# A change to a kernel

A Trainium2 kernel in raw Bass. Each change is traced through the code before it is run; then its result is given, and at the end why.

## The inputs

From the reference program:

~~~python
kernel_name = 'mk_conv_preact_d1_conv_nhwc256_5f45c2'
_drawn_inputs = setup_inputs
def setup_inputs(seed: int = 0):
    np.random.seed(seed)
    _w = jnp.asarray
    def _rec_inputs():
        import jax
        import jax.numpy as jnp
        _gk = jax.random.key(seed)
        x = -8.268e-05 + 0.9999 * jax.random.normal(jax.random.fold_in(_gk, 1), (16, 112, 112, 256), jnp.float32)
        return x
    x = _rec_inputs()
    def _L0_conv_setup():
        import jax, jax.numpy as jnp
        import numpy as np
        @jax.custom_vjp
        def ste_sign(x):
            return jnp.where(x >= 0, jnp.ones((), x.dtype), -jnp.ones((), x.dtype))
        def _ste_fwd(x):
            return (ste_sign(x), x)
        def _ste_bwd(x, g):
            return (g * (jnp.abs(x) <= 1).astype(g.dtype),)
        ste_sign.defvjp(_ste_fwd, _ste_bwd)
        key = jax.random.key(seed)
        k1, k2 = jax.random.split(key)
        x = jax.random.normal(k1, (16, 112, 112, 256), dtype=jnp.float32)
        kernel = jax.random.normal(k2, (3, 3, 256, 1), dtype=jnp.float32) * 0.1
        return {'x': x, 'kernel': kernel}
    _L0_conv_all = _L0_conv_setup()
    _L0_conv_in = {k: v for k, v in _L0_conv_all.items() if k in ('kernel', )}
    del _L0_conv_all
    return {
        "x": x,
        "L0_conv_kernel": _L0_conv_in["kernel"],
    }
def setup_inputs(seed=0):
    import zlib
    import numpy as np
    out = dict(_drawn_inputs(seed))
    spreads = {}
    factors = {}
    for name, (base, spread) in spreads.items():
        noise = np.random.default_rng([zlib.crc32(name.encode()), seed]).standard_normal(out[name].shape)
        drawn = base * np.exp(spread * noise) if base else spread * noise
        out[name] = jnp.asarray(drawn.astype(out[name].dtype))
    for name, factor in factors.items():
        out[name] = (out[name] * factor).astype(out[name].dtype)
    return out
~~~

## The kernel

This version passes the check below.

~~~python
from contextlib import ExitStack
import concourse.bass as bass
from concourse import mybir
F32 = mybir.dt.float32
FP8 = mybir.dt.float8e4
U8 = mybir.dt.uint8
U32 = mybir.dt.uint32
ALU = mybir.AluOpType
ACT = mybir.ActivationFunctionType
IMAGES, H, W, C = 16, 112, 112, 256
TAPS = 3
GC = 8
QC = 4
QUADS = GC // QC
HALVES = 2
HC = C // HALVES
GROUPS = HC // GC
SIDES = 2
SW = W // SIDES
CHUNKS = 4
CW = W // CHUNKS
PAIR = 2
PAIRS = GROUPS // PAIR
PC = PAIR * GC
HALF_STEPS = SIDES * PAIRS
STEPS = HALVES * HALF_STEPS
SUMS = SIDES * HALVES * GROUPS
MEANS = HALVES * PAIRS
LEAD = 2
SIGN_BUFS = 4
SIGN_BYTES = PC * (SW + 1)
CONV_BUFS = 3
MATS = TAPS * GC
FULL = 128
GROUP_BYTES = MATS * H + FULL - H
PERIOD = 4
FIRST = 1
def conv_preact(nc: bass.Bass, x: bass.AP, kern: bass.AP, out: bass.AP):
    kern_rows = kern.rearrange("a b c m -> a (b c m)")
    x_rows = x.rearrange("b h w c -> (b h) w c")
    out_rows = out.rearrange("b h w c -> (b h) w c")
    TC = TAPS * C
    with ExitStack() as ctx:
        def sb(name, shape, dt):
            return ctx.enter_context(nc.sbuf_tensor(name, shape, dt))
        def sem(name):
            return ctx.enter_context(nc.semaphore(name))
        pixels = sb("pixels", [FULL, SIDES, SW + 1, 3, HC], F32)
        bands = sb("bands", [H, GROUPS * GROUP_BYTES], FP8)
        pattern = sb("pattern", [H, C // GC, MATS, PERIOD], FP8)
        signs = sb("signs", [H, SIGN_BUFS, SIGN_BYTES], FP8)
        sums = sb("sums", [H, SIDES, HALVES, GROUPS], F32)
        means = sb("means", [H, HALVES, GROUPS], F32)
        unread = sb("unread", [H, 2, SW, GC], U8)
        averager = sb("averager", [H, H], F32)
        in_band = sb("in_band", [H, H], F32)
        mask = sb("mask", [H, H], U8)
        conv = [ctx.enter_context(nc.psum_tensor(f"conv{i}", [FULL, GC * FULL], F32))
                for i in range(CONV_BUFS)]
        averages = [ctx.enter_context(nc.psum_tensor(f"averages{q}", [H, 512], F32))
                    for q in range(2)]
        loaded = [sem(f"loaded{s}") for s in range(SIDES)]
        first_stored = [sem(f"first_stored{j}") for j in range(CHUNKS)]
        second_stored = [sem(f"second_stored{j}") for j in range(CHUNKS)]
        taps_cleared = sem("taps_cleared")
        taps_loaded = sem("taps_loaded")
        averager_ready = sem("averager_ready")
        mask_step = sem("mask_step")
        pads_ready = sem("pads_ready")
        pattern_step = sem("pattern_step")
        bands_ready = sem("bands_ready")
        edge_saved = sem("edge_saved")
        sums_ready = sem("sums_ready")
        averages_ready = sem("averages_ready")
        means_ready = sem("means_ready")
        signs_ready = sem("signs_ready")
        conv_ready = sem("conv_ready")
        added = sem("added")
        taps = bands[:, 0:PERIOD * TC * 4].bitcast(F32).rearrange("p (x j) -> p x j", x=PERIOD)
        band_words = bands[:, :].bitcast(U32).rearrange("p (g n) -> p g n", g=GROUPS)
        pattern_words = pattern[:, :, :, :].rearrange("p g m b -> p g (m b)").bitcast(U32)
        mask_words = mask[:, :].bitcast(U32)
        PW = PERIOD // 4
        def second(odd):
            return 0 if odd else 2
        def side_signs(s):
            return signs[:, s % SIGN_BUFS, :].rearrange("p (q w c) -> p q w c", q=PC // QC, c=QC)
        def columns(side):
            return slice(side, side + SW)
        def place(half, odd):
            return FIRST if half == 0 else second(odd)
        block = ctx.enter_context(nc.Block())
        @block.sync
        def _(sp):
            def chunk(j):
                side = j // 2
                return side, slice(side + j % 2 * CW, side + (j % 2 + 1) * CW)
            def load(i, j):
                rows = H
                side, cols = chunk(j)
                low = 0 if i % 2 else 1
                sp.dma_start(pixels[0:rows, side, cols, low:low + 2, :],
                             x_rows[i * H:i * H + rows, j * CW:(j + 1) * CW, :].rearrange(
                                 "r w (t c) -> r w t c", t=HALVES)).then_inc(loaded[side], 16)
            def store(i, j, at, half, stored):
                side, cols = chunk(j)
                sp.dma_start(out_rows[i * H:(i + 1) * H, j * CW:(j + 1) * CW,
                                      half * HC:(half + 1) * HC],
                             pixels[0:H, side, cols, at, :]).then_inc(stored[j], 16)
            def store_second(i):
                sp.wait_ge(added, STEPS * (i + 1))
                for j in range(CHUNKS):
                    store(i, j, second(i % 2), 1 - i % 2, second_stored)
            load(0, 0)
            sp.wait_ge(taps_cleared, 2)
            for r in range(PERIOD):
                rows = taps[r:H:PERIOD, :, :]
                for dh_hi, dh_lo in (((0, 0), (1, 2)) if r == PERIOD - 1 else
                                     ((0, 1), (2, 2)) if r == 0 else ((0, 2),)):
                    places = range((r + 1 - dh_lo) % PERIOD, (r + 1 - dh_hi) % PERIOD + 1)
                    src = kern_rows[dh_lo:(dh_hi - 1 if dh_hi else None):-1, :]
                    sp.dma_start(rows[:, places[0]:places[-1] + 1, :],
                                 src.unsqueeze(0).to_broadcast([H // PERIOD, len(places), TC])
                                 ).then_inc(taps_loaded, 16)
            for j in range(1, CHUNKS):
                load(0, j)
            for i in range(IMAGES):
                if i:
                    store_second(i - 1)
                for side in range(SIDES):
                    sp.wait_ge(added, STEPS * i + PAIRS * (side + 1))
                    here = range(side * 2, side * 2 + 2)
                    for j in here:
                        store(i, j, FIRST, i % 2, first_stored)
                    if i + 1 < IMAGES:
                        for j in here:
                            sp.wait_ge(first_stored[j], 16 * (i + 1))
                            if i:
                                sp.wait_ge(second_stored[j], 16 * i)
                            load(i + 1, j)
            store_second(IMAGES - 1)
            for j in range(CHUNKS):
                sp.wait_ge(first_stored[j], 16 * IMAGES)
                sp.wait_ge(second_stored[j], 16 * IMAGES)
        @block.gpsimd
        def _(pool):
            nc.gpsimd.memset(taps[:, 0:PERIOD // 2, :], 0.0).then_inc(taps_cleared, 1)
            nc.gpsimd.memset(averager[:, :], 1.0 / (H * W * GC)).then_inc(averager_ready, 1)
            nc.gpsimd.memset(in_band[:, :], 255.0).then_inc(mask_step, 1)
            pool.wait_ge(mask_step, 1)
            nc.gpsimd.affine_select(out=in_band[:, :], in_=in_band[:, :], compare_op=ALU.is_ge,
                                    fill=0.0, base=1, pattern=[[1, H]],
                                    channel_multiplier=-1).then_inc(mask_step, 1)
            pool.wait_ge(mask_step, 2)
            nc.gpsimd.affine_select(out=in_band[:, :], in_=in_band[:, :], compare_op=ALU.is_ge,
                                    fill=0.0, base=1, pattern=[[-1, H]],
                                    channel_multiplier=1).then_inc(mask_step, 1)
            pool.wait_ge(mask_step, 3)
            nc.gpsimd.tensor_copy(mask[:, :], in_band[:, :]).then_inc(mask_step, 1)
        @block.scalar
        def _(act):
            def side_sums(i, side, k, at, after_first):
                for g in range(GROUPS):
                    n = k * GROUPS + g
                    if after_first or n >= 2:
                        act.wait_ge(sums_ready, i * SUMS + n - 1)
                    nc.scalar.activation(unread[:, g % 2, :, :],
                                         pixels[0:H, side, columns(side), at,
                                                g * GC:(g + 1) * GC],
                                         ACT.Copy,
                                         accum_out=sums[:, side, k % HALVES, g:g + 1]
                                         ).then_inc(sums_ready, 1)
                    if side == SIDES - 1 and g % PAIR == PAIR - 1:
                        half, q = k % HALVES, g // PAIR
                        act.wait_ge(averages_ready, i * MEANS + half * PAIRS + q + 1)
                        nc.scalar.copy(means[:, half, q * PAIR:(q + 1) * PAIR],
                                       averages[q % 2][:, 0:PAIR]).then_inc(means_ready, 1)
            def image(i, odd, after_first=True):
                both = slice(0, 2) if odd else slice(1, 3)
                act.wait_ge(loaded[0], 16 * 2 * (i + 1))
                if after_first:
                    act.wait_ge(signs_ready, (i - 1) * STEPS + HALF_STEPS)
                nc.scalar.copy(pixels[0:H, 1, 0, both, :],
                               pixels[0:H, 0, SW - 1, both, :]).then_inc(edge_saved, 1)
                side_sums(i, 0, 0, FIRST, after_first)
                side_sums(i, 0, 1, second(odd), after_first)
                act.wait_ge(loaded[1], 16 * 2 * (i + 1))
                nc.scalar.copy(pixels[0:H, 0, SW, both, :],
                               pixels[0:H, 1, 1, both, :]).then_inc(edge_saved, 1)
                side_sums(i, 1, 2, FIRST, after_first)
                if after_first:
                    act.wait_ge(signs_ready, i * STEPS)
                side_sums(i, 1, 3, second(odd), after_first)
            image(0, False, after_first=False)
            image(1, True)
            with act.Fori(1, IMAGES // 2) as r:
                for odd in range(2):
                    image(r * 2 + odd, odd)
        @block.tensor
        def _(pe):
            pe.wait_ge(averager_ready, 1)
            pe.wait_ge(pads_ready, 1)
            def pair_averages(i, half, q):
                pe.wait_ge(sums_ready, i * SUMS + (HALVES + half) * GROUPS + PAIR * (q + 1))
                for side in range(SIDES):
                    average = nc.tensor.matmul(averages[q % 2][:, 0:PAIR], averager[:, :],
                                               sums[:, side, half, q * PAIR:(q + 1) * PAIR],
                                               start=side == 0, stop=side == SIDES - 1)
                average.then_inc(averages_ready, 1)
            def channel(sums_to, moving, g, c, side):
                for dw in (1, 0, 2):
                    at = g * GROUP_BYTES + (dw * GC + c) * H
                    lo = max(0, 1 - dw - side)
                    hi = min(SW, SW + 2 - dw - side)
                    off = dw - 1 + side
                    product = nc.tensor.matmul(sums_to[:, lo:hi], bands[:, at:at + FULL],
                                               moving[:, lo + off:hi + off],
                                               start=dw == 1, stop=dw == 2)
                return product
            def step(i, s, after_first):
                half, side, q = s // HALF_STEPS, s // PAIRS % SIDES, s % PAIRS
                if half and side == 0:
                    pe.wait_ge(bands_ready, GROUPS * (i + 1) + PAIR * (q + 1))
                elif s < PAIRS and not after_first:
                    pe.wait_ge(bands_ready, PAIR * (q + 1))
                pe.wait_ge(signs_ready, i * STEPS + s + 1)
                if s >= CONV_BUFS:
                    pe.wait_ge(added, i * STEPS + s + 1 - CONV_BUFS)
                elif after_first:
                    pe.wait_ge(added, i * STEPS)
                pe.nop(nofuse=True)
                sums_to = conv[s % CONV_BUFS][:, :].rearrange("p (c w) -> p c w", c=PC)
                for c in range(PC):
                    product = channel(sums_to[:, c, :], side_signs(s)[:, c // QC, :, c % QC],
                                      q * PAIR + c // GC, c % GC, side)
                product.then_inc(conv_ready, 1)
            def image(i, after_first=True):
                pair_averages(i, 0, 0)
                pair_averages(i, 0, 1)
                for s in range(STEPS):
                    step(i, s, after_first)
                    if s + 2 < PAIRS:
                        pair_averages(i, 0, s + 2)
                    elif PAIRS <= s < HALF_STEPS:
                        pair_averages(i, 1, s - PAIRS)
            image(0, after_first=False)
            image(1)
            with pe.Fori(1, IMAGES // 2) as r:
                for odd in range(2):
                    image(r * 2 + odd)
        @block.vector
        def _(dve):
            nc.vector.memset(taps[:, PERIOD // 2:, :], 0.0).then_inc(taps_cleared, 1)
            dve.wait_ge(taps_loaded, 16 * (PERIOD + 2))
            nc.vector.tensor_scalar(taps[:, :, :], taps[:, :, :], 0.0, 4.0,
                                    ALU.is_ge, ALU.mult).then_inc(pattern_step, 1)
            dve.wait_ge(pattern_step, 1)
            for dw in range(TAPS):
                nc.vector.tensor_scalar(
                    pattern[:, :, dw * GC:(dw + 1) * GC, :],
                    taps[:, :, dw * C:(dw + 1) * C].rearrange("p x (g c) -> p g c x", c=GC),
                    2.0, None, ALU.subtract, saturate=False).then_inc(pattern_step, 1)
            dve.wait_ge(pattern_step, 1 + TAPS)
            pads = band_words[:, :, MATS * H // 4:]
            nc.vector.memset(pads, 0).then_inc(pads_ready, 1)
            dve.wait_ge(mask_step, 4)
            def build(half, g):
                dst = band_words[:, g, 0:MATS * H // 4].rearrange("p (m a b) -> p m a b",
                                                                  m=MATS, b=PW)
                src = pattern_words[:, half * GROUPS + g, :].rearrange("p (m b) -> p m b", b=PW)
                src = src.unsqueeze(2).to_broadcast([H, MATS, H // PERIOD, PW])
                msk = mask_words.rearrange("p (a b) -> p a b", b=PW)
                msk = msk.unsqueeze(1).to_broadcast([H, MATS, H // PERIOD, PW])
                nc.vector.tensor_tensor(dst, msk, src, ALU.bitwise_and).then_inc(bands_ready, 1)
            def sign(i, s, odd):
                half, side, q = s // HALF_STEPS, s // PAIRS % SIDES, s % PAIRS
                if side == 0:
                    dve.wait_ge(means_ready, i * MEANS + half * PAIRS + q + 1)
                    dve.nop(nofuse=True)
                for k in range(PAIR):
                    g = q * PAIR + k
                    src = pixels[0:H, side, :, place(half, odd), g * GC:(g + 1) * GC]
                    compared = nc.vector.tensor_scalar(
                        side_signs(s)[:, k * QUADS:(k + 1) * QUADS, :, :],
                        src.rearrange("p w (q c) -> p q w c", c=QC),
                        means[:, half, g:g + 1], 0.5, ALU.is_ge, ALU.subtract, saturate=False)
                compared.then_inc(signs_ready, 1)
            def add(i, s, odd):
                half, side, q = s // HALF_STEPS, s // PAIRS % SIDES, s % PAIRS
                dve.wait_ge(conv_ready, i * STEPS + s + 1)
                here = pixels[0:H, side, columns(side), place(half, odd), q * PC:(q + 1) * PC]
                result = conv[s % CONV_BUFS][0:H, :].rearrange("p (c w) -> p w c", c=PC)
                nc.vector.tensor_tensor(here, here, result[:, 0:SW, :],
                                        ALU.add).then_inc(added, 1)
            def image(i, odd):
                dve.wait_ge(edge_saved, SIDES * (i + 1))
                for s in range(LEAD):
                    sign(i, s, odd)
                for s in range(STEPS):
                    if s + LEAD < STEPS:
                        sign(i, s + LEAD, odd)
                    ahead = s + 1 - HALF_STEPS
                    if s == HALF_STEPS:
                        for g in range(PAIR):
                            build(1 - odd, g)
                    if 0 < ahead < PAIRS:
                        for g in range(ahead * PAIR, (ahead + 1) * PAIR):
                            build(1 - odd, g)
                    add(i, s, odd)
            for g in range(GROUPS):
                build(0, g)
            for i in range(2):
                image(i, i)
            with dve.Fori(1, IMAGES // 2) as r:
                for odd in range(2):
                    image(r * 2 + odd, odd)
def kernel(x, L0_conv_kernel):
    import numpy as np
    import concourse.bacc as bacc
    from concourse.bass_utils import run_bass_kernel_spmd
    nc = bacc.Bacc("TRN2", target_bir_lowering=False, num_devices=1, dynamic_dma_scratch_size=1024)
    arrays = {"x_dram": np.ascontiguousarray(x), "kern_dram": np.ascontiguousarray(L0_conv_kernel)}
    ins = [nc.dram_tensor(n, a.shape, mybir.dt.from_np(a.dtype), kind="ExternalInput").ap()
           for n, a in arrays.items()]
    out = nc.dram_tensor("out_dram", x.shape, F32, kind="ExternalOutput").ap()
    conv_preact(nc, *ins, out)
    r = run_bass_kernel_spmd(nc, [arrays], core_ids=[0])
    return r.results[0]["out_dram"]
~~~

## The check

Each version is built for the chip and then run in the instruction-level simulator with its race detector on. The run must end, and the outputs must be finite and agree with the reference within bounds. A version can fail by a data race, a semaphore race, a deadlock, NaN or inf, wrong values, a read of memory that it has not written, or a refusal by the build. The simulator fills memory that was never written with NaN and refuses most reads of bytes that still belong to an earlier tile.

## Change 1, to the kernel above

~~~diff
--- before.py
+++ after.py
@@ -5,6 +5,7 @@
 FP8 = mybir.dt.float8e4
 U8 = mybir.dt.uint8
 U32 = mybir.dt.uint32
+I32 = mybir.dt.int32
 ALU = mybir.AluOpType
 ACT = mybir.ActivationFunctionType
 IMAGES, H, W, C = 16, 112, 112, 256
@@ -13,55 +14,57 @@
 QC = 4
 QUADS = GC // QC
 HALVES = 2
-HC = C // HALVES
-GROUPS = HC // GC
+GROUPS = C // GC
+HALF_GROUPS = GROUPS // HALVES
 SIDES = 2
 SW = W // SIDES
-CHUNKS = 4
-CW = W // CHUNKS
+SLOTS = 3
+PIECES = 8
+CW = SW // PIECES
+STORE_LEAD = 3
 PAIR = 2
 PAIRS = GROUPS // PAIR
+HALF_PAIRS = PAIRS // HALVES
 PC = PAIR * GC
-HALF_STEPS = SIDES * PAIRS
-STEPS = HALVES * HALF_STEPS
-SUMS = SIDES * HALVES * GROUPS
-MEANS = HALVES * PAIRS
+STEPS = SIDES * PAIRS
+SUMS = SIDES * GROUPS
 LEAD = 2
-SIGN_BUFS = 4
+SIGN_BUFS = 3
 SIGN_BYTES = PC * (SW + 1)
 CONV_BUFS = 3
 MATS = TAPS * GC
 FULL = 128
 GROUP_BYTES = MATS * H + FULL - H
-PERIOD = 4
-FIRST = 1
+PERIOD = 8
+ROUND = 3
 def conv_preact(nc: bass.Bass, x: bass.AP, kern: bass.AP, out: bass.AP):
     kern_rows = kern.rearrange("a b c m -> a (b c m)")
     x_rows = x.rearrange("b h w c -> (b h) w c")
     out_rows = out.rearrange("b h w c -> (b h) w c")
     TC = TAPS * C
+    LOAD_ROWS = FULL
     with ExitStack() as ctx:
         def sb(name, shape, dt):
             return ctx.enter_context(nc.sbuf_tensor(name, shape, dt))
         def sem(name):
             return ctx.enter_context(nc.semaphore(name))
-        pixels = sb("pixels", [FULL, SIDES, SW + 1, 3, HC], F32)
-        bands = sb("bands", [H, GROUPS * GROUP_BYTES], FP8)
-        pattern = sb("pattern", [H, C // GC, MATS, PERIOD], FP8)
+        slots = sb("slots", [FULL, SLOTS, SW + 1, C], F32)
+        bands = sb("bands", [H, HALF_GROUPS * GROUP_BYTES], FP8)
+        pattern = sb("pattern", [H, GROUPS, MATS, PERIOD], FP8)
         signs = sb("signs", [H, SIGN_BUFS, SIGN_BYTES], FP8)
-        sums = sb("sums", [H, SIDES, HALVES, GROUPS], F32)
-        means = sb("means", [H, HALVES, GROUPS], F32)
-        unread = sb("unread", [H, 2, SW, GC], U8)
-        averager = sb("averager", [H, H], F32)
-        in_band = sb("in_band", [H, H], F32)
-        mask = sb("mask", [H, H], U8)
+        sums = sb("sums", [H, SIDES, GROUPS], F32)
+        unread = sb("unread", [H, SW, GC], U8)
+        averager = sb("averager", [H, 1], F32)
+        word_mask = sb("word_mask", [H, H // 4], I32)
         conv = [ctx.enter_context(nc.psum_tensor(f"conv{i}", [FULL, GC * FULL], F32))
                 for i in range(CONV_BUFS)]
-        averages = [ctx.enter_context(nc.psum_tensor(f"averages{q}", [H, 512], F32))
-                    for q in range(2)]
-        loaded = [sem(f"loaded{s}") for s in range(SIDES)]
-        first_stored = [sem(f"first_stored{j}") for j in range(CHUNKS)]
-        second_stored = [sem(f"second_stored{j}") for j in range(CHUNKS)]
+        averages = ctx.enter_context(nc.psum_tensor("averages", [H, 512], F32))
+        unread_too = ctx.enter_context(nc.psum_tensor("unread_too", [H, 512], F32))
+        means = sums[:, 1, :]
+        left_loaded = [sem(f"left_loaded{j}") for j in range(ROUND)]
+        edge_loaded = sem("edge_loaded")
+        right_loaded = sem("right_loaded")
+        stored = [[sem(f"stored{s}_{k}") for k in range(PIECES)] for s in range(SIDES)]
         taps_cleared = sem("taps_cleared")
         taps_loaded = sem("taps_loaded")
         averager_ready = sem("averager_ready")
@@ -69,49 +72,62 @@
         pads_ready = sem("pads_ready")
         pattern_step = sem("pattern_step")
         bands_ready = sem("bands_ready")
-        edge_saved = sem("edge_saved")
+        edges_saved = sem("edges_saved")
         sums_ready = sem("sums_ready")
         averages_ready = sem("averages_ready")
         means_ready = sem("means_ready")
         signs_ready = sem("signs_ready")
         conv_ready = sem("conv_ready")
         added = sem("added")
-        taps = bands[:, 0:PERIOD * TC * 4].bitcast(F32).rearrange("p (x j) -> p x j", x=PERIOD)
-        band_words = bands[:, :].bitcast(U32).rearrange("p (g n) -> p g n", g=GROUPS)
-        pattern_words = pattern[:, :, :, :].rearrange("p g m b -> p g (m b)").bitcast(U32)
-        mask_words = mask[:, :].bitcast(U32)
+        TAP_BYTES = PERIOD * TC * 4
+        taps = bands[:, 0:TAP_BYTES].bitcast(F32).rearrange("p (x j) -> p x j", x=PERIOD)
+        spare_bytes = 4 * (H + H // 4 + PERIOD)
+        spare = bands[:, TAP_BYTES:TAP_BYTES + spare_bytes].bitcast(F32)
+        place_mask = bands[:, TAP_BYTES + spare_bytes:TAP_BYTES + spare_bytes + PERIOD].bitcast(U8)
+        in_band, in_word, in_place = (spare[:, 0:H], spare[:, H:H + H // 4],
+                                      spare[:, H + H // 4:])
+        band_words = bands[:, :].bitcast(U32).rearrange("p (g n) -> p g n", g=HALF_GROUPS)
+        band_ints = bands[:, :].bitcast(I32).rearrange("p (g n) -> p g n", g=HALF_GROUPS)
+        pattern_words = pattern[:, :, :, :].rearrange("p g m b -> p (g m b)").bitcast(U32)
+        pattern_ints = pattern[:, :, :, :].rearrange("p g m b -> p g (m b)").bitcast(I32)
         PW = PERIOD // 4
-        def second(odd):
-            return 0 if odd else 2
-        def side_signs(s):
-            return signs[:, s % SIGN_BUFS, :].rearrange("p (q w c) -> p q w c", q=PC // QC, c=QC)
+        def slot_of(image, side):
+            return (SIDES * image + side) % SLOTS
         def columns(side):
             return slice(side, side + SW)
-        def place(half, odd):
-            return FIRST if half == 0 else second(odd)
+        def step_of(s):
+            side, t = s // PAIRS, s % PAIRS
+            return side, (t + HALF_PAIRS * side) % PAIRS
+        def step_signs(s):
+            return signs[:, s % SIGN_BUFS, :].rearrange("p (q w c) -> p q w c", q=PC // QC, c=QC)
         block = ctx.enter_context(nc.Block())
         @block.sync
         def _(sp):
-            def chunk(j):
-                side = j // 2
-                return side, slice(side + j % 2 * CW, side + (j % 2 + 1) * CW)
-            def load(i, j):
-                rows = H
-                side, cols = chunk(j)
-                low = 0 if i % 2 else 1
-                sp.dma_start(pixels[0:rows, side, cols, low:low + 2, :],
-                             x_rows[i * H:i * H + rows, j * CW:(j + 1) * CW, :].rearrange(
-                                 "r w (t c) -> r w t c", t=HALVES)).then_inc(loaded[side], 16)
-            def store(i, j, at, half, stored):
-                side, cols = chunk(j)
-                sp.dma_start(out_rows[i * H:(i + 1) * H, j * CW:(j + 1) * CW,
-                                      half * HC:(half + 1) * HC],
-                             pixels[0:H, side, cols, at, :]).then_inc(stored[j], 16)
-            def store_second(i):
-                sp.wait_ge(added, STEPS * (i + 1))
-                for j in range(CHUNKS):
-                    store(i, j, second(i % 2), 1 - i % 2, second_stored)
-            load(0, 0)
+            def piece(side, k):
+                return (slice(side + k * CW, side + (k + 1) * CW),
+                        slice(side * SW + k * CW, side * SW + (k + 1) * CW))
+            def load(i, side, k):
+                rows = LOAD_ROWS if i < IMAGES - 1 else H
+                cols, at = piece(side, k)
+                landed = (left_loaded[i % ROUND] if side == 0 else edge_loaded if k == 0 else right_loaded)
+                sp.dma_start(slots[0:rows, slot_of(i, side), cols, :],
+                             x_rows[i * H:i * H + rows, at, :]).then_inc(landed, 16)
+            def store(i, side, k):
+                cols, at = piece(side, k)
+                sp.dma_start(out_rows[i * H:(i + 1) * H, at, :],
+                             slots[0:H, slot_of(i, side), cols, :]).then_inc(stored[side][k], 16)
+            def turn(i, side, ahead):
+                sp.wait_ge(added, STEPS * i + PAIRS * (side + 1))
+                for k in range(PIECES + STORE_LEAD):
+                    if k < PIECES:
+                        store(i, side, k)
+                    n = k - STORE_LEAD
+                    if n >= 0 and ahead < IMAGES:
+                        sp.wait_ge(stored[side][n], 16 * (i + 1))
+                        if side == 0 and n + 1 < PIECES:
+                            sp.wait_ge(stored[side][n + 1], 16 * (i + 1))
+                        load(ahead, 1 - side, n)
+            load(0, 0, 0)
             sp.wait_ge(taps_cleared, 2)
             for r in range(PERIOD):
                 rows = taps[r:H:PERIOD, :, :]
@@ -122,89 +138,112 @@
                     sp.dma_start(rows[:, places[0]:places[-1] + 1, :],
                                  src.unsqueeze(0).to_broadcast([H // PERIOD, len(places), TC])
                                  ).then_inc(taps_loaded, 16)
-            for j in range(1, CHUNKS):
-                load(0, j)
+            for i, side in ((0, 0), (0, 1), (1, 0)):
+                for k in range(1 if (i, side) == (0, 0) else 0, PIECES):
+                    load(i, side, k)
             for i in range(IMAGES):
-                if i:
-                    store_second(i - 1)
-                for side in range(SIDES):
-                    sp.wait_ge(added, STEPS * i + PAIRS * (side + 1))
-                    here = range(side * 2, side * 2 + 2)
-                    for j in here:
-                        store(i, j, FIRST, i % 2, first_stored)
-                    if i + 1 < IMAGES:
-                        for j in here:
-                            sp.wait_ge(first_stored[j], 16 * (i + 1))
-                            if i:
-                                sp.wait_ge(second_stored[j], 16 * i)
-                            load(i + 1, j)
-            store_second(IMAGES - 1)
-            for j in range(CHUNKS):
-                sp.wait_ge(first_stored[j], 16 * IMAGES)
-                sp.wait_ge(second_stored[j], 16 * IMAGES)
+                turn(i, 0, i + 1)
+                turn(i, 1, i + 2)
+            for side in range(SIDES):
+                for k in range(PIECES):
+                    sp.wait_ge(stored[side][k], 16 * IMAGES)
         @block.gpsimd
         def _(pool):
             nc.gpsimd.memset(taps[:, 0:PERIOD // 2, :], 0.0).then_inc(taps_cleared, 1)
             nc.gpsimd.memset(averager[:, :], 1.0 / (H * W * GC)).then_inc(averager_ready, 1)
-            nc.gpsimd.memset(in_band[:, :], 255.0).then_inc(mask_step, 1)
+            nc.gpsimd.memset(in_band, 255.0)
+            nc.gpsimd.memset(in_word, 1.0).then_inc(mask_step, 1)
             pool.wait_ge(mask_step, 1)
-            nc.gpsimd.affine_select(out=in_band[:, :], in_=in_band[:, :], compare_op=ALU.is_ge,
-                                    fill=0.0, base=1, pattern=[[1, H]],
+            nc.gpsimd.affine_select(out=in_band, in_=in_band, compare_op=ALU.is_ge,
+                                    fill=0.0, base=1, pattern=[[1, H]], channel_multiplier=-1)
+            nc.gpsimd.affine_select(out=in_word, in_=in_word, compare_op=ALU.is_ge,
+                                    fill=0.0, base=4, pattern=[[4, H // 4]],
                                     channel_multiplier=-1).then_inc(mask_step, 1)
             pool.wait_ge(mask_step, 2)
-            nc.gpsimd.affine_select(out=in_band[:, :], in_=in_band[:, :], compare_op=ALU.is_ge,
-                                    fill=0.0, base=1, pattern=[[-1, H]],
+            nc.gpsimd.affine_select(out=in_band, in_=in_band, compare_op=ALU.is_ge,
+                                    fill=0.0, base=1, pattern=[[-1, H]], channel_multiplier=1)
+            nc.gpsimd.affine_select(out=in_word, in_=in_word, compare_op=ALU.is_ge,
+                                    fill=0.0, base=1, pattern=[[-4, H // 4]],
                                     channel_multiplier=1).then_inc(mask_step, 1)
             pool.wait_ge(mask_step, 3)
-            nc.gpsimd.tensor_copy(mask[:, :], in_band[:, :]).then_inc(mask_step, 1)
+            nc.gpsimd.tensor_copy(word_mask[:, :], in_word).then_inc(mask_step, 1)
+            pool.wait_ge(mask_step, 4)
+            pool.wait_ge(pattern_step, 5 + TAPS)
+            def build(g):
+                dst = band_ints[:, g % HALF_GROUPS, 0:MATS * H // 4].rearrange(
+                    "p (m a b) -> p m a b", m=MATS, b=PW)
+                src = pattern_ints[:, g, :].rearrange("p (m b) -> p m b", b=PW)
+                src = src.unsqueeze(2).to_broadcast([H, MATS, H // PERIOD, PW])
+                msk = word_mask[:, :].rearrange("p (a b) -> p a b", b=PW)
+                msk = msk.unsqueeze(1).to_broadcast([H, MATS, H // PERIOD, PW])
+                nc.gpsimd.tensor_tensor(dst, src, msk, ALU.mult).then_inc(bands_ready, 1)
+            def image(i):
+                for side in range(SIDES):
+                    for t in range(HALF_PAIRS):
+                        pool.wait_ge(conv_ready, i * STEPS + side * PAIRS + t + 1)
+                        for k in range(PAIR):
+                            build((1 - side) * HALF_GROUPS + t * PAIR + k)
+            for g in range(HALF_GROUPS):
+                build(g)
+            image(0)
+            with pool.Fori(0, (IMAGES - 1) // ROUND) as r:
+                for j in range(ROUND):
+                    image(r * ROUND + j + 1)
         @block.scalar
         def _(act):
-            def side_sums(i, side, k, at, after_first):
+            def side_sums(i, j, side, after_first):
+                def save_means(q):
+                    act.wait_ge(averages_ready, i * PAIRS + q + 1)
+                    nc.scalar.copy(means[:, q * PAIR:(q + 1) * PAIR],
+                                   averages[:, q % 2 * PAIR:(q % 2 + 1) * PAIR]
+                                   ).then_inc(means_ready, 1)
                 for g in range(GROUPS):
-                    n = k * GROUPS + g
+                    n = side * GROUPS + g
                     if after_first or n >= 2:
                         act.wait_ge(sums_ready, i * SUMS + n - 1)
-                    nc.scalar.activation(unread[:, g % 2, :, :],
-                                         pixels[0:H, side, columns(side), at,
-                                                g * GC:(g + 1) * GC],
-                                         ACT.Copy,
-                                         accum_out=sums[:, side, k % HALVES, g:g + 1]
+                    unused = unread[:, :, :] if g % 2 else unread_too[:, 0:SW * GC].rearrange(
+                        "p (w c) -> p w c", c=GC)
+                    nc.scalar.activation(unused,
+                                         slots[0:H, slot_of(j, side), columns(side),
+                                               g * GC:(g + 1) * GC],
+                                         ACT.Copy, accum_out=sums[:, side, g:g + 1]
                                          ).then_inc(sums_ready, 1)
-                    if side == SIDES - 1 and g % PAIR == PAIR - 1:
-                        half, q = k % HALVES, g // PAIR
-                        act.wait_ge(averages_ready, i * MEANS + half * PAIRS + q + 1)
-                        nc.scalar.copy(means[:, half, q * PAIR:(q + 1) * PAIR],
-                                       averages[q % 2][:, 0:PAIR]).then_inc(means_ready, 1)
-            def image(i, odd, after_first=True):
-                both = slice(0, 2) if odd else slice(1, 3)
-                act.wait_ge(loaded[0], 16 * 2 * (i + 1))
-                if after_first:
-                    act.wait_ge(signs_ready, (i - 1) * STEPS + HALF_STEPS)
-                nc.scalar.copy(pixels[0:H, 1, 0, both, :],
-                               pixels[0:H, 0, SW - 1, both, :]).then_inc(edge_saved, 1)
-                side_sums(i, 0, 0, FIRST, after_first)
-                side_sums(i, 0, 1, second(odd), after_first)
-                act.wait_ge(loaded[1], 16 * 2 * (i + 1))
-                nc.scalar.copy(pixels[0:H, 0, SW, both, :],
-                               pixels[0:H, 1, 1, both, :]).then_inc(edge_saved, 1)
-                side_sums(i, 1, 2, FIRST, after_first)
+                    if side == 1 and g % PAIR == PAIR - 1:
+                        q = g // PAIR
+                        if q == 0:
+                            save_means(0)
+                        elif q > 1:
+                            save_means(q - 1)
+                if side == 1:
+                    save_means(PAIRS - 1)
+            def image(i, j, round_, after_first=True):
+                act.wait_ge(left_loaded[j], 16 * PIECES * (round_ + 1))
+                side_sums(i, j, 0, after_first)
+                act.wait_ge(edge_loaded, 16 * (i + 1))
+                left, right = slot_of(j, 0), slot_of(j, 1)
+                nc.scalar.copy(slots[0:H, right, 0, :], slots[0:H, left, SW - 1, :])
+                nc.scalar.copy(slots[0:H, left, SW, :], slots[0:H, right, 1, :]
+                               ).then_inc(edges_saved, 1)
+                act.wait_ge(right_loaded, 16 * (PIECES - 1) * (i + 1))
                 if after_first:
                     act.wait_ge(signs_ready, i * STEPS)
-                side_sums(i, 1, 3, second(odd), after_first)
-            image(0, False, after_first=False)
-            image(1, True)
-            with act.Fori(1, IMAGES // 2) as r:
-                for odd in range(2):
-                    image(r * 2 + odd, odd)
+                side_sums(i, j, 1, after_first)
+            image(0, 0, 0, after_first=False)
+            with act.Fori(0, (IMAGES - 1) // ROUND) as r:
+                for j in range(ROUND):
+                    image(r * ROUND + j + 1, (j + 1) % ROUND, r + (j + 1) // ROUND)
         @block.tensor
         def _(pe):
             pe.wait_ge(averager_ready, 1)
             pe.wait_ge(pads_ready, 1)
-            def pair_averages(i, half, q):
-                pe.wait_ge(sums_ready, i * SUMS + (HALVES + half) * GROUPS + PAIR * (q + 1))
+            def pair_averages(i, q):
+                pe.wait_ge(sums_ready, i * SUMS + GROUPS + PAIR * (q + 1))
+                if q >= 2:
+                    pe.wait_ge(means_ready, i * PAIRS + q - 1)
                 for side in range(SIDES):
-                    average = nc.tensor.matmul(averages[q % 2][:, 0:PAIR], averager[:, :],
-                                               sums[:, side, half, q * PAIR:(q + 1) * PAIR],
+                    average = nc.tensor.matmul(averages[:, q % 2 * PAIR:(q % 2 + 1) * PAIR],
+                                               averager[:, :].to_broadcast([H, H]),
+                                               sums[:, side, q * PAIR:(q + 1) * PAIR],
                                                start=side == 0, stop=side == SIDES - 1)
                 average.then_inc(averages_ready, 1)
             def channel(sums_to, moving, g, c, side):
@@ -218,10 +257,12 @@
                                                start=dw == 1, stop=dw == 2)
                 return product
             def step(i, s, after_first):
-                half, side, q = s // HALF_STEPS, s // PAIRS % SIDES, s % PAIRS
-                if half and side == 0:
-                    pe.wait_ge(bands_ready, GROUPS * (i + 1) + PAIR * (q + 1))
-                elif s < PAIRS and not after_first:
+                side, q = step_of(s)
+                built = HALF_GROUPS * (SIDES * i + 1)
+                if s % PAIRS >= HALF_PAIRS:
+                    pe.wait_ge(bands_ready, built + HALF_GROUPS * side
+                               + PAIR * (q % HALF_PAIRS + 1))
+                elif s < HALF_PAIRS and not after_first:
                     pe.wait_ge(bands_ready, PAIR * (q + 1))
                 pe.wait_ge(signs_ready, i * STEPS + s + 1)
                 if s >= CONV_BUFS:
@@ -231,89 +272,78 @@
                 pe.nop(nofuse=True)
                 sums_to = conv[s % CONV_BUFS][:, :].rearrange("p (c w) -> p c w", c=PC)
                 for c in range(PC):
-                    product = channel(sums_to[:, c, :], side_signs(s)[:, c // QC, :, c % QC],
-                                      q * PAIR + c // GC, c % GC, side)
+                    product = channel(sums_to[:, c, :], step_signs(s)[:, c // QC, :, c % QC],
+                                      q % HALF_PAIRS * PAIR + c // GC, c % GC, side)
                 product.then_inc(conv_ready, 1)
             def image(i, after_first=True):
-                pair_averages(i, 0, 0)
-                pair_averages(i, 0, 1)
+                pair_averages(i, 0)
+                pair_averages(i, 1)
                 for s in range(STEPS):
                     step(i, s, after_first)
                     if s + 2 < PAIRS:
-                        pair_averages(i, 0, s + 2)
-                    elif PAIRS <= s < HALF_STEPS:
-                        pair_averages(i, 1, s - PAIRS)
+                        pair_averages(i, s + 2)
             image(0, after_first=False)
-            image(1)
-            with pe.Fori(1, IMAGES // 2) as r:
-                for odd in range(2):
-                    image(r * 2 + odd)
+            with pe.Fori(0, (IMAGES - 1) // ROUND) as r:
+                for j in range(ROUND):
+                    image(r * ROUND + j + 1)
         @block.vector
         def _(dve):
             nc.vector.memset(taps[:, PERIOD // 2:, :], 0.0).then_inc(taps_cleared, 1)
             dve.wait_ge(taps_loaded, 16 * (PERIOD + 2))
             nc.vector.tensor_scalar(taps[:, :, :], taps[:, :, :], 0.0, 4.0,
                                     ALU.is_ge, ALU.mult).then_inc(pattern_step, 1)
-            dve.wait_ge(pattern_step, 1)
+            dve.wait_ge(mask_step, 3)
+            nc.vector.tensor_reduce(in_place, in_band.rearrange("p (a x) -> p x a", x=PERIOD),
+                                    mybir.AxisListType.X, ALU.add).then_inc(pattern_step, 1)
+            dve.wait_ge(pattern_step, 2)
+            nc.vector.tensor_copy(place_mask[:, :], in_place).then_inc(pattern_step, 1)
             for dw in range(TAPS):
                 nc.vector.tensor_scalar(
                     pattern[:, :, dw * GC:(dw + 1) * GC, :],
                     taps[:, :, dw * C:(dw + 1) * C].rearrange("p x (g c) -> p g c x", c=GC),
                     2.0, None, ALU.subtract, saturate=False).then_inc(pattern_step, 1)
-            dve.wait_ge(pattern_step, 1 + TAPS)
+            dve.wait_ge(pattern_step, 3 + TAPS)
+            words = pattern_words.rearrange("p (n b) -> p n b", b=PW)
+            places = place_mask[:, :].bitcast(U32).unsqueeze(1).to_broadcast(
+                [H, GROUPS * MATS, PW])
+            nc.vector.tensor_tensor(words, places, words, ALU.bitwise_and).then_inc(pattern_step, 1)
             pads = band_words[:, :, MATS * H // 4:]
+            dve.wait_ge(mask_step, 4)
             nc.vector.memset(pads, 0).then_inc(pads_ready, 1)
-            dve.wait_ge(mask_step, 4)
-            def build(half, g):
-                dst = band_words[:, g, 0:MATS * H // 4].rearrange("p (m a b) -> p m a b",
-                                                                  m=MATS, b=PW)
-                src = pattern_words[:, half * GROUPS + g, :].rearrange("p (m b) -> p m b", b=PW)
-                src = src.unsqueeze(2).to_broadcast([H, MATS, H // PERIOD, PW])
-                msk = mask_words.rearrange("p (a b) -> p a b", b=PW)
-                msk = msk.unsqueeze(1).to_broadcast([H, MATS, H // PERIOD, PW])
-                nc.vector.tensor_tensor(dst, msk, src, ALU.bitwise_and).then_inc(bands_ready, 1)
-            def sign(i, s, odd):
-                half, side, q = s // HALF_STEPS, s // PAIRS % SIDES, s % PAIRS
+            dve.wait_ge(pads_ready, 1)
+            dve.nop(nofuse=True).then_inc(pattern_step, 1)
+            def sign(i, j, s):
+                side, q = step_of(s)
                 if side == 0:
-                    dve.wait_ge(means_ready, i * MEANS + half * PAIRS + q + 1)
+                    dve.wait_ge(means_ready, i * PAIRS + q + 1)
                     dve.nop(nofuse=True)
                 for k in range(PAIR):
                     g = q * PAIR + k
-                    src = pixels[0:H, side, :, place(half, odd), g * GC:(g + 1) * GC]
+                    src = slots[0:H, slot_of(j, side), :, g * GC:(g + 1) * GC]
                     compared = nc.vector.tensor_scalar(
-                        side_signs(s)[:, k * QUADS:(k + 1) * QUADS, :, :],
+                        step_signs(s)[:, k * QUADS:(k + 1) * QUADS, :, :],
                         src.rearrange("p w (q c) -> p q w c", c=QC),
-                        means[:, half, g:g + 1], 0.5, ALU.is_ge, ALU.subtract, saturate=False)
+                        means[:, g:g + 1], 0.5, ALU.is_ge, ALU.subtract, saturate=False)
                 compared.then_inc(signs_ready, 1)
-            def add(i, s, odd):
-                half, side, q = s // HALF_STEPS, s // PAIRS % SIDES, s % PAIRS
+            def add(i, j, s):
+                side, q = step_of(s)
                 dve.wait_ge(conv_ready, i * STEPS + s + 1)
-                here = pixels[0:H, side, columns(side), place(half, odd), q * PC:(q + 1) * PC]
+                here = slots[0:H, slot_of(j, side), columns(side), q * PC:(q + 1) * PC]
                 result = conv[s % CONV_BUFS][0:H, :].rearrange("p (c w) -> p w c", c=PC)
                 nc.vector.tensor_tensor(here, here, result[:, 0:SW, :],
                                         ALU.add).then_inc(added, 1)
-            def image(i, odd):
-                dve.wait_ge(edge_saved, SIDES * (i + 1))
+            def image(i, j):
+                dve.wait_ge(edges_saved, i + 1)
                 for s in range(LEAD):
-                    sign(i, s, odd)
+                    sign(i, j, s)
                 for s in range(STEPS):
                     if s + LEAD < STEPS:
-                        sign(i, s + LEAD, odd)
-                    ahead = s + 1 - HALF_STEPS
-                    if s == HALF_STEPS:
-                        for g in range(PAIR):
-                            build(1 - odd, g)
-                    if 0 < ahead < PAIRS:
-                        for g in range(ahead * PAIR, (ahead + 1) * PAIR):
-                            build(1 - odd, g)
-                    add(i, s, odd)
-            for g in range(GROUPS):
-                build(0, g)
-            for i in range(2):
-                image(i, i)
-            with dve.Fori(1, IMAGES // 2) as r:
-                for odd in range(2):
-                    image(r * 2 + odd, odd)
+                        sign(i, j, s + LEAD)
+                    add(i, j, s)
+            image(0, 0)
+            with dve.Fori(0, (IMAGES - 1) // ROUND) as r:
+                for j in range(ROUND):
+                    image(r * ROUND + j + 1, (j + 1) % ROUND)
 def kernel(x, L0_conv_kernel):
     import numpy as np
     import concourse.bacc as bacc
~~~

### Trace

1. Hunks in order.
 - Constants: GROUPS 32, HALF_GROUPS 16, SLOTS 3, PIECES 8, CW 7, PAIRS 16, STEPS 32, SUMS 64, SIGN_BUFS 3, PERIOD 8, ROUND 3.
 - Tensors: `pixels` becomes `slots`; `bands` holds 16 groups; `means` aliases `sums[:, 1, :]`; `averager` is [H, 1]; `averages` is one PSUM bank; `unread_too` is another. Setup masks live in `bands` after the taps.
 - SP: piecewise stores and loads over three rotating slots, with 128-row loads.
 - Pool: int masks, and all band builds by int32 multiply.
 - ACT: whole-group sums, edge copies, delayed `save_means`.
 - PE: new step order, new bands waits, broadcast `averager`.
 - DVE: place mask, AND on the pattern, no builds.

2. Space per partition. `slots` 3·57·256·4 = 175104; `bands` 16·2704 = 43264; `pattern` 32·24·8 = 6144; `signs` 3·912 = 2736; `sums` 256; `unread` 448; `averager` 4; `word_mask` 112. Sum 228068. The limit is a little under 229376 − 1024 = 228352. Rounding each tensor up to 32 bytes adds 60, giving 228128, still inside. PSUM: 3·2 + 1 + 1 = 8 banks.

3. Setup bytes. Taps end at 24576, the spare floats at 25168, `place_mask` at 25176. All of the spare lies in group 9 (24336 to 27040), whose pad is at 27024, so no pad memset touches it. The pads that lie over taps are written after `wait_ge(pattern_step, 3 + TAPS)`, when the taps reads are done.

4. Tap DMAs, PERIOD 8. Row residue 0 gives places 0..1 from kernel rows 1,0 and place 7 from row 2; residue 7 gives place 0 from row 0 and places 6..7 from rows 2,1; the others one DMA each. That is 10 DMAs, which equals `PERIOD + 2`.

5. Are the bands right? `in_place` sums 255 over rows of one residue; at most one is in a band of three, so 255 or 0. The AND zeroes every other place. `word_mask` is 1 when 4a+4 ≥ p and 4a ≤ p+1, the words that touch p−1..p+1. For p=0 only word 0, places 0 and 1. For p=3 words 0 and 1, places 2,3 and 4. Correct.

6. Does the Pool multiply lose bits if computed in fp32? The Trainium skill's GPSIMD page promises exact integers for add only. A word holds at most three adjacent nonzero bytes of 0x40 or 0xC0. The top three leave the lowest set bit at 14; the low three span bits 23 to 6. Each magnitude fits 24 bits, and the factor is 0 or 1, so the product is exact either way.

7. `pattern_step` rises: taps 1, reduce 2, copy 3, three subtracts to 6, AND 7, nop 8. Pool waits for `5 + TAPS` = 8, which is every increment, so taps and masks are dead before `build` overwrites them. The nop follows `wait_ge(pads_ready, 1)`.

8. Bands rotation. PE side 0 uses pairs 0..15, side 1 uses 8..15 then 0..7. Pool waits `conv_ready` i·32+t+1, then writes groups 16+2t, 17+2t over pair t. PE step 8 of image 0 waits 16+2 = 18; step 24 waits 34; image 1 step 8 waits 50, against 48 after image 0's builds. Consistent, and image 1's steps 0..7 use groups awaited at steps 24..31.

9. Slots. `turn(i, 0)` stores slot 2i mod 3 and loads right(i+1), slot 2i+3, the same one. Load n writes columns 1+7n..7+7n, overlapping stored pieces n and n+1, both awaited. `turn(i, 1)` loads left(i+2) into slot 2i+1; columns 7n..7n+6 overlap pieces n−1 and n, both awaited by then. Column 56 of left is read by signs only, finished at `added` ≥ 32i+16. The last 128-row load ends at row 14·112+128 = 1696 of 1792.

10. Load semaphores. `left_loaded[i % 3]` at 128·(round+1): image 3 uses index 0, round 1. `right_loaded` for image i+1 is incremented only after adds of image i, which depend on ACT's earlier wait. No foreign increment can meet a wait.

11. Edges. ACT writes right column 0 after `edge_loaded`; that load had waited for store piece 0 of the old left slot. DVE adds start after `edges_saved`, so column 55 is copied unmodified. The first copy carries no increment, but ScalarE is a strict FIFO and the second copy's increment follows it.

12. `means` over `sums`. `save_means(q)` runs after `averages_ready`, so PE has read that pair. The next image's side-1 sums wait `signs_ready` ≥ i·STEPS, when every scalar read has finished. Side-0 sums of the next image follow `save_means(15)`, hence follow all PE reads.

13. Signs: `sign(s+2)` writes buffer (s−1) mod 3 after `add(s−1)` waited on `conv_ready`. Closed by program order and that wait.

14. Deadlock? Pair s+2 follows PE step s, which needs sign s and, from s=3, `added` s−2. `sign(s+2)` needs means s+3, saved by ACT after that pair. Pair 15 needs 14 means, and `save_means(13)` runs after g=29. The end runs `save_means(14)` then `(15)`. No cycle.

15. `averages` in one bank: could PE write pair q while ACT reads pair q−1? PE waits for sums of 2q+1 and `means_ready` q−1, covering q−2 only. ACT issues `save_means(q - 1)` straight after group 2q+1. Nothing orders the two, and the skill's PSUM page says the hazard is per bank × quadrant. The bytes, columns 0:2 and 2:4, are disjoint. In time, PE has a full step of 48 matmuls between pair q−1 and pair q for q ≥ 2, while ACT needs only two 448-element activations, so the read normally lands during the step. For q=1, `save_means(0)` precedes g=2 and is ordered. A possible fault, not a certain one. The matmul groups open and close in turn, so `start` clears no live sum.

16. `unread_too` is written in fp32 by ACT only, 448 of 512 columns, with reuse two groups apart guarded by `sums_ready` n−1. The broadcast `averager` is a free-dimension step of 0 on a PE operand.

17. Weighing: values, counts and slots close. The riskiest access is the shared `averages` bank; byte reuse there is closed by `pe.wait_ge(means_ready, i * PAIRS + q - 1)`, and bank overlap is kept apart only by timing. The next risk is the small SBUF margin. The forecast is a pass, with a bank conflict as the main alternative.

Verdict before the run: it passes the check (chance of passing: 70 in 100).

### Result

The version failed with a data race.

~~~text
PsumBankConflict: PSUM bank conflict (core 0): PE WRITE(averages) and the earlier Activation READ(averages) both use PSUM bank 6, partitions 0-31, and nothing orders them: the earlier instruction is Activation instruction #42 and engine PE is only synchronized with Activation instructions through #41.
Prior Instruction I-1385 : ACT TensorCopy wait:S[averages_ready]>=2 out=[dt.float32@sums_set+34:[[64, 112], [1, 2]]] in=[dt.float32@averages_set+2:[[512, 112], [1, 2]]]  update:S[means_ready]++1
Current Instruction I-2552 :  PE Matmult wait:S[means_ready]>=1 out=[dt.float32@averages_set:[[512, 112], [1, 2]]] in=[dt.float32@sums_set+4:[[64, 112], [1, 2]], dt.float32@averager_set:[[1, 112], [0, 112]]] start_tensor_calc=True stop_tensor_calc=False tile_size=(128, 128) tile_position=(0, 0) 
~~~

## Trying a fix

Step 15 found it: the PE write is pair 2 (`sums` column 4), whose wait is only `means_ready` >= 1. Activation #42 is `save_means(1)`, reading `averages` column 2 in the same bank 6; its completion makes the count 2, which `q - 1` leaves out.

~~~diff
--- before.py
+++ after.py
@@ -240,5 +240,5 @@
                 pe.wait_ge(sums_ready, i * SUMS + GROUPS + PAIR * (q + 1))
                 if q >= 2:
-                    pe.wait_ge(means_ready, i * PAIRS + q - 1)
+                    pe.wait_ge(means_ready, i * PAIRS + q)
                 for side in range(SIDES):
                     average = nc.tensor.matmul(averages[:, q % 2 * PAIR:(q % 2 + 1) * PAIR],
~~~

Pair q now starts after `save_means(q - 1)`, the last earlier read of the bank. That copy needs only pair q-1 and the sums pair q already awaits, so no cycle arises; pair 15 awaits `save_means(14)`, issued before `save_means(15)`. Pairs 0 and 1 stay ordered through `sums_ready`. No bytes are added. The remaining risk is a later fault hidden by this early stop, such as one in slot or band rotation. Chance of passing: 85 in 100.

The patched version passed the check.

The run confirms that waiting for `save_means(q - 1)` before pair q removes the reported conflict, and no second fault shows; the patched version was not run on a chip. The patch cures the fault. It gives up the possible overlap of pair q's matmuls with that copy and keeps every part of the change. The printed code shows no other place to mend: pairs 0 and 1 are ordered through `sums_ready`.

## Why change 1 failed

By the message and the Trainium skill's PSUM page, accesses by two engines need an order by bank and quadrant, so disjoint columns do not help. Before the change, `averages[q % 2]` used two banks, and each mean was saved before the next pair's sums.

On a chip an overlap raises `PSUM_COLLISION` and can spoil the read, by the PSUM page. Whether these two overlap in time is not run.

The trace in hindsight. Step 15 found the exact pair of accesses and wrote "Nothing orders the two", then set it aside because "the read normally lands during the step". The check asks for an order, not for likely timing, so for the check "A possible fault, not a certain one" was false.

The timing argument was also unsupported. The same group 2q+1 both meets the sums wait of `pair_averages(i, q)` and comes directly before `save_means(q - 1)`. The 48 matmuls may already be finished when that group completes, so PE and ACT can start together. Comparing the awaited `means_ready` value with the one that covers the latest save shows the gap before any run.

Step 17 repeated the error with "kept apart only by timing" and still forecast a pass.

The SBUF sum, the setup bytes, the 10 tap DMAs and the slot rotation recount correctly.

To carry over. When two PSUM banks are merged into one with alternating columns, or a PSUM read is moved behind later work, check that the writer is ordered, by a wait of its own or through another ordered instruction, after the most recent read by another engine in that bank and the same 32-partition quadrants. Disjoint columns and expected timing do not provide that order.
